# A change to a kernel

A Trainium2 kernel in Tile for eight cores. Each change is traced through the code before it is run; then its result is given, and at the end why.

## The inputs

From the reference program:

~~~python
kernel_name = 'mk_decoder_preln_d1_seqx_r4_ea51df'
~~~

The reference program's inputs, by name, type and shape, before any split over the cores:

~~~text
x: bfloat16 [4, 1024, 256]
ctx_1024: bfloat16 [4, 64, 256]
L0_attn_W_qkv: bfloat16 [256, 768]
L0_attn_b_qkv: bfloat16 [768]
L0_attn_W_out: bfloat16 [256, 256]
L0_attn_b_out: bfloat16 [256]
L0_xattn_Wq: bfloat16 [256, 256]
L0_xattn_bq: bfloat16 [256]
L0_xattn_Wk: bfloat16 [256, 256]
L0_xattn_bk: bfloat16 [256]
L0_xattn_Wv: bfloat16 [256, 256]
L0_xattn_bv: bfloat16 [256]
L0_xattn_Wo: bfloat16 [256, 256]
L0_xattn_bo: bfloat16 [256]
L0_ffn_W_fc: bfloat16 [1024, 256]
L0_ffn_ln_w: bfloat16 [1024]
L0_ffn_ln_b: bfloat16 [1024]
L0_ffn_W_proj: bfloat16 [256, 1024]
~~~

## The kernel

This version passes the check below.

~~~python
import numpy as np
import concourse.bass as bass
from concourse import mybir
F32 = mybir.dt.float32
BF16 = mybir.dt.bfloat16
ACTF = mybir.ActivationFunctionType
ALU = mybir.AluOpType
AXX = mybir.AxisListType.X
P = 128
E = 256
H = 16
D = 16
HID = 1024
LN_EPS = 1e-5
ALL8 = ("core_a", "core_b", "hbm")
def input_shard_spec():
    return {
        "x": (("core_a", "core_b"), "hbm", None),
        "ctx_1024": (("core_a", "core_b"), None, None),
        "L0_ffn_W_fc": (ALL8, None),
        "L0_ffn_W_proj": (None, ALL8),
        "L0_ffn_ln_w": (ALL8,),
        "L0_ffn_ln_b": (ALL8,),
    }
def peer(arm, src_rank, dst_rank):
    from concourse.libnrt import PhysicalAddress, get_dma_mask_from_physical, logical_to_physical_core_id
    base = arm.logical - arm.logical % 8
    src = logical_to_physical_core_id(base + src_rank, arm.node_id_4)
    dst = logical_to_physical_core_id(base + dst_rank, arm.node_id_4)
    pa = PhysicalAddress.from_phys(dst, node_id=arm.node_id_4)
    return pa.pnc, pa.rid, get_dma_mask_from_physical(src, dst)
def kernel(tc, ins, outs):
    from contextlib import ExitStack
    with ExitStack() as st:
        build(tc, ins, outs[0], st)
def build(tc, ins, out, st):
    nc = tc.nc
    V, A, T, G = nc.vector, nc.scalar, nc.tensor, nc.gpsimd
    cpool = st.enter_context(tc.tile_pool(name="const", bufs=1))
    wpool = st.enter_context(tc.tile_pool(name="work", bufs=2))
    ppool = st.enter_context(tc.tile_pool(name="probs", bufs=8))
    psS = st.enter_context(tc.tile_pool(name="psS", bufs=2, space=bass.MemoryType.PSUM))
    psO = st.enter_context(tc.tile_pool(name="psO", bufs=1, space=bass.MemoryType.PSUM))
    psX = st.enter_context(tc.tile_pool(name="psX", bufs=1, space=bass.MemoryType.PSUM))
    psM = st.enter_context(tc.tile_pool(name="psM", bufs=2, space=bass.MemoryType.PSUM))
    def misc(shape, dt=F32):
        return psM.tile(shape, dt, name="misc")
    def bigp(shape):
        return psS.tile(shape, F32, name="S")
    def const(shape, dt, name):
        return cpool.tile(shape, dt, name=name)
    A.preload_act_table_set("natural_log_exp_and_others")
    xv = ins["x"][0].rearrange("(p t) d -> p t d", t=4)
    xt = [const([P, n, E], BF16, f"xt{i}") for i, n in enumerate((1, 1, 2))]
    xs = [xt[0][:, 0, :], xt[1][:, 0, :], xt[2][:, 0, :], xt[2][:, 1, :]]
    hm = np.zeros((P, 136), np.float32)
    hm[:, :128] = np.eye(P)
    for p in range(P):
        hm[p, 128 + p // 16] = 1.0
    import ml_dtypes
    cst_d = nc.inline_tensor(hm.astype(ml_dtypes.bfloat16), name="cst_d")
    cst = const([P, 136], BF16, "cst")
    ident = cst[:, 0:128]
    wq = ins["L0_attn_W_qkv"][:, :].rearrange("(k p) n -> p k n", p=P)
    wqkv = [const([P, 2, E], BF16, f"wqkv{i}") for i in range(3)]
    rows = const([1, 3, E], BF16, "rows")
    nc.sync.dma_start(out=xt[0][:], in_=xv[:, 0:1, :])
    A.dma_start(out=wqkv[0][:], in_=wq[:, :, 0:256])
    nc.sync.dma_start(out=cst[:], in_=cst_d[:, :])
    bqc = const([P, 2], BF16, "bqc")
    A.dma_start(out=bqc[:], in_=ins["L0_attn_b_qkv"][0:256].rearrange("(c p) -> p c", p=P))
    nc.sync.dma_start(out=xt[1][:], in_=xv[:, 1:2, :])
    A.dma_start(out=wqkv[1][:], in_=wq[:, :, 256:512])
    nc.sync.dma_start(out=xt[2][:], in_=xv[:, 2:4, :])
    nc.sync.dma_start(out=wqkv[2][:], in_=wq[:, :, 512:768])
    epsc = const([P, 1], F32, "epsc")
    V.memset(epsc[:], LN_EPS)
    mhalf = const([P, 2], F32, "mhalf")
    V.memset(mhalf[:], -0.5)
    ones_row = const([1, P], BF16, "ones_row")
    V.memset(ones_row[:], 1.0)
    ones_b = const([P, P], BF16, "ones_b")
    V.memset(ones_b[:], 1.0)
    ones_f = const([P, P], F32, "ones_f")
    V.memset(ones_f[:], 1.0)
    scr = const([P, 512], BF16, "scr")
    V.memset(scr[:], 0.0)
    b2row = const([P, E], BF16, "b2row")
    V.memset(b2row[:], 0.0)
    bqf = const([P, 2], F32, "bqf")
    KV = [const([P, 2, 528], BF16, f"KV{g}") for g in range(4)]
    for g in range(2):
        V.memset(KV[g][:, :, 256:528].rearrange("p s (h e) -> p s h e", e=17)[:, :, :, 16:17], 16.0)
    def Kap(t, c):
        return KV[t // 2][:, t % 2, c * P:(c + 1) * P]
    def Vap(t):
        return KV[t // 2][:, t % 2, 256:528].rearrange("p (h e) -> p h e", e=17)
    mask8 = const([P, 8, P], BF16, "mask8")
    xnT = [const([P, 2, P], BF16, f"xnT{u}") for u in range(4)]
    Qm = [const([P, 2, 8, P], BF16, f"Qm{u}") for u in range(4)]
    QT = [const([P, 2, P], BF16, f"QT{u}") for u in range(4)]
    def rstd_pool(var, n):
        ve = wpool.tile([P, n], F32, name="ln_ve")
        V.tensor_scalar(ve[:], var, LN_EPS, None, ALU.add)
        rs = wpool.tile([P, n], F32, name="ln_rs")
        G.tensor_tensor(rs[:], ve[:], mhalf[:, :n], ALU.pow)
        return rs
    def stats(t, mv):
        bs = wpool.tile([P, 6], F32, name="u_bs")
        V.bn_stats(bs[:], xs[t])
        V.bn_aggr(mv, bs[:])
    def rstd_act(mv, n):
        lg = wpool.tile([P, n], F32, name="u_lg")
        A.activation(lg[:], mv, ACTF.Ln, bias=epsc[:])
        rs = wpool.tile([P, n], F32, name="u_rs")
        A.activation(rs[:], lg[:], ACTF.Exp, scale=-0.5)
        return rs
    def unit_norm(t, mean, rs):
        xn = wpool.tile([P, E], BF16, name="u_xn")
        V.tensor_scalar(xn[:], xs[t], mean, rs, ALU.subtract, ALU.mult)
        return xn
    def unit_T(t, xn):
        tp = misc([P, 2, P], BF16)
        for k in range(2):
            T.transpose(tp[:, k, :], xn[:, k * P:(k + 1) * P], ident)
        V.tensor_copy(xnT[t][:], tp[:])
    def unit_q(t, q):
        for c in range(2):
            for k in range(2):
                T.matmul(q[:, c * P:(c + 1) * P], lhsT=wqkv[0][:, k, c * P:(c + 1) * P], rhs=xnT[t][:, k, :],
                         start=(k == 0), stop=(k == 1))
    def unit_k(t, kk):
        for c in range(2):
            for k in range(2):
                T.matmul(kk[:, c * P:(c + 1) * P], lhsT=wqkv[1][:, k, c * P:(c + 1) * P], rhs=xnT[t][:, k, :],
                         start=(k == 0), stop=(k == 1))
    def unit_v(t):
        v = misc([P, E])
        for k in range(2):
            T.matmul(v[:], lhsT=xnT[t][:, k, :], rhs=wqkv[2][:, k, :], start=(k == 0), stop=(k == 1))
        V.tensor_copy(Vap(t)[:, :, 0:16], v[:].rearrange("p (h d) -> p h d", d=16))
    def qmask(u, c, j):
        hs = slice(j * 4, j * 4 + 4)
        V.tensor_tensor(Qm[u][:, c, hs, :], QT[u][:, c, :].unsqueeze(1).to_broadcast([P, 4, P]),
                        mask8[:, hs, :], ALU.mult)
    def load_w(name):
        t = const([P, 2, E], BF16, "w_" + name)
        nc.sync.dma_start(out=t[:], in_=ins[name][:, :].rearrange("(k p) n -> p k n", p=P))
        return t
    fcs = const([P, E], BF16, "fcs")
    nc.sync.dma_start(out=fcs[:], in_=ins["L0_ffn_W_fc"][:, :])
    pjs = const([P, 2, P], BF16, "pjs")
    nc.sync.dma_start(out=pjs[:], in_=ins["L0_ffn_W_proj"][:, :].rearrange("(k p) h -> p k h", p=P))
    wout = load_w("L0_attn_W_out")
    ctxt = const([64, E], BF16, "ctxt")
    nc.sync.dma_start(out=ctxt[:], in_=ins["ctx_1024"][0])
    wk2 = load_w("L0_xattn_Wk")
    wq2 = load_w("L0_xattn_Wq")
    wv2 = load_w("L0_xattn_Wv")
    wo2 = load_w("L0_xattn_Wo")
    cols = const([P, 6], BF16, "cols")
    lnwb = const([P, 2], BF16, "lnwb")
    G.dma_start(out=cols[:, 0:2], in_=ins["L0_attn_b_qkv"][512:768].rearrange("(c p) -> p c", p=P))
    G.dma_start(out=rows[:, 1, :], in_=ins["L0_attn_b_out"][:].unsqueeze(0))
    G.dma_start(out=lnwb[:, 0:1], in_=ins["L0_ffn_ln_w"][:].unsqueeze(1))
    G.dma_start(out=lnwb[:, 1:2], in_=ins["L0_ffn_ln_b"][:].unsqueeze(1))
    def late_loads():
        G.dma_start(out=cols[:, 2:4], in_=ins["L0_xattn_bv"][:].rearrange("(c p) -> p c", p=P))
        G.dma_start(out=cols[:, 4:6], in_=ins["L0_xattn_bq"][:].rearrange("(c p) -> p c", p=P))
        G.dma_start(out=rows[:, 2, :], in_=ins["L0_xattn_bo"][:].unsqueeze(0))
    W = {}
    def transpose_w(src, name):
        dst = const([P, 2, E], BF16, name)
        tp = misc([P, 2, E], BF16)
        for o in range(2):
            for k in range(2):
                T.transpose(tp[:, k, o * P:(o + 1) * P], src[:, o, k * P:(k + 1) * P], ident)
        V.tensor_copy(dst[:], tp[:])
        return dst
    def prep_x():
        lr = const([P, 2, P], BF16, "lr")
        sc = const([P, 2], F32, "bsc")
        V.tensor_scalar(sc[:], cols[:, 0:2], 1.0 / 16.0, None, ALU.mult)
        for k in range(2):
            V.tensor_scalar(lr[:, k, :], ones_b[:], sc[:, k:k + 1], None, ALU.mult)
        yield
        bp = misc([P, E])
        for k in range(2):
            T.matmul(bp[:], lhsT=lr[:, k, :], rhs=wout[:, k, :], start=(k == 0), stop=False)
        T.matmul(bp[:], lhsT=ones_row[:], rhs=rows[:, 1, :], start=False, stop=True)
        b1 = const([P, E], F32, "b1")
        V.tensor_copy(b1[:], bp[:])
        W["b1"] = b1
        yield
        ctxT = const([P, 2, 2, 64], BF16, "ctxT")
        ctp = misc([P, 2, 64], BF16)
        for k in range(2):
            T.transpose(ctp[:, k, :], ctxt[:, k * P:(k + 1) * P], cst[0:64, 0:64])
        V.tensor_copy(ctxT[:], ctp[:].unsqueeze(2).to_broadcast([P, 2, 2, 64]))
        yield
        wkT = transpose_w(wk2, "wkT")
        yield
        K2m = const([P, 2, 8, 64], BF16, "K2m")
        k2 = misc([P, 2, 64])
        for c in range(2):
            for k in range(2):
                T.matmul(k2[:, c, :], lhsT=wkT[:, k, c * P:(c + 1) * P], rhs=ctxT[:, k, 0, :],
                         start=(k == 0), stop=(k == 1))
        k2s = const([P, 2, 64], BF16, "k2s")
        V.tensor_copy(k2s[:], k2[:])
        for c in range(2):
            V.tensor_tensor(K2m[:, c], k2s[:, c, :].unsqueeze(1).to_broadcast([P, 8, 64]),
                            mask8[:, :, 0:64], ALU.mult)
            yield
        W["A"] = const([P, 2, 2, 512], BF16, "A2")
        for c in range(2):
            for k in range(2):
                ap = misc([P, 512])
                T.matmul(ap[:], lhsT=wq2[:, c, k * P:(k + 1) * P], rhs=K2m[:, c].rearrange("p h m -> p (h m)"),
                         start=True, stop=True)
                V.tensor_copy(W["A"][:, k, c, :], ap[:])
                yield
        W["Aok"] = 1
        cb = misc([P, 8])
        for pr in range(8):
            c, g = pr // 4, pr % 4
            T.matmul(cb[:, pr:pr + 1], lhsT=K2m[:, c, 2 * g:2 * g + 2, :], rhs=cols[:, 4 + c:5 + c],
                     start=True, stop=True)
        cbs = const([P, 8], F32, "cbs")
        V.tensor_copy(cbs[:], cb[:])
        yield
        wvT = transpose_w(wv2, "wvT")
        yield
        ecb = const([P, 8], F32, "ecb")
        A.activation(ecb[:], cbs[:], ACTF.Exp, scale=0.25)
        yield
        v2 = misc([P, E])
        for k in range(2):
            T.matmul(v2[:], lhsT=ctxT[:, k, :, :], rhs=wvT[:, k, :], start=(k == 0), stop=(k == 1))
        v2v = v2[:].rearrange("p (pr two d) -> p pr two d", two=2, d=16)
        for i in range(2):
            hs = slice(64 * i, 64 * i + 64)
            V.tensor_tensor(V2x[hs, :, i, 0:16], v2v[hs, :, i, :],
                            ecb[hs].unsqueeze(2).to_broadcast([64, 8, 16]), ALU.mult)
            V.tensor_copy(V2x[hs, :, i, 16:17], ecb[hs].unsqueeze(2))
        yield
        W["woT"] = transpose_w(wo2, "woT")
        yield
        bp = misc([1, E])
        for k in range(2):
            T.matmul(bp[:], lhsT=cols[:, 2 + k:3 + k], rhs=W["woT"][:, k, :], start=(k == 0), stop=False)
        T.matmul(bp[:], lhsT=ones_row[0:1, 0:1], rhs=rows[:, 2, :], start=False, stop=True)
        V.tensor_copy(b2row[0:1, :], bp[:])
        W["b2"] = b2row
        yield
    V2x = const([P, 8, 2, 17], BF16, "V2x")
    xb = const([P, 4, E], BF16, "xb")
    asum = const([P, 2], F32, "asum")
    gall = const([P, 8, 2], F32, "gall")
    wsh = const([P, 770], BF16, "wsh")
    wts = const([P, 8, 770], BF16, "wts")
    lnwf = const([P, 2], F32, "lnwf")
    def prep_pool():
        G.memset(V2x[:], 0.0)
        G.memset(wsh[:, 512:513], 1.0)
        G.memset(wsh[:, 513:514], -1.0)
        G.tensor_copy(lnwf[:], lnwb[:])
        yield
        while "b1" not in W:
            yield
        for t in range(4):
            G.tensor_tensor(xb[:, t, :], xs[t], W["b1"][:], ALU.add)
            yield
        W["xb"] = 1
    def prep_f(cc):
        V.tensor_reduce(asum[:, 0:1], fcs[:], AXX, ALU.add, apply_absolute_value=True)
        V.tensor_reduce(asum[:, 1:2], pjs[:].rearrange("p a b -> p (a b)"), AXX, ALU.add, apply_absolute_value=True)
        cc.remote_dma_broadcast_einops(gall[:].rearrange("p r w -> p r w"), asum[:], remote_sem=cc.sems[2],
                                       repeat="R p f -> S p R f")
        cc.wait_inc(cc.sems[2], 16, acquire=[gall[:]])
        for _ in range(14):
            yield
        gsum = const([P, 2], F32, "gsum")
        V.tensor_reduce(gsum[:], gall[:].rearrange("p r w -> p w r"), AXX, ALU.add)
        yield
        gm = misc([P, 2])
        T.matmul(gm[:], lhsT=ones_f[:], rhs=gsum[:], start=True, stop=True)
        thr = const([P, 2, 2], F32, "thr")
        V.tensor_scalar(thr[:, :, 0], gm[:], 1.0 / (HID * E), 1e-6, ALU.mult, ALU.add)
        V.tensor_scalar(thr[:, :, 1], thr[:, :, 0], -0.5, None, ALU.mult)
        V.tensor_scalar(thr[:, :, 0], thr[:, :, 0], 0.5, None, ALU.mult)
        yield
        tern = []
        for wi, w in enumerate((fcs[:], pjs[:].rearrange("p a b -> p (a b)"))):
            ta = const([P, E], BF16, f"ta{wi}")
            tb = const([P, E], BF16, f"tb{wi}")
            V.tensor_scalar(ta[:], w, thr[:, wi, 1:2], 1.0, ALU.is_ge, ALU.subtract)
            V.tensor_scalar(tb[:], w, thr[:, wi, 0:1], None, ALU.is_gt)
            V.tensor_tensor(tb[:], tb[:], ta[:], ALU.add)
            tern.append(tb)
            yield
        yield
        tp = misc([P, 2, 2, P], BF16)
        for wi in range(2):
            for k in range(2):
                T.transpose(tp[:, wi, k, :], tern[wi][:, k * P:(k + 1) * P], ident)
        V.tensor_copy(wsh[:, 0:256], tp[:, 0])
        wp0 = const([P, E], BF16, "wp0")
        V.tensor_copy(wp0[:], tp[:, 1])
        yield
        G.tensor_scalar(wsh[:, 256:512], wp0[:], lnwf[:, 0:1], None, ALU.mult)
        G.tensor_scalar(wsh[:, 514:770], wp0[:], lnwf[:, 1:2], None, ALU.mult)
        cc.remote_dma_broadcast_einops(wts[:], wsh[:], remote_sem=cc.sems[3], repeat="R p f -> S p R f")
        cc.wait_inc(cc.sems[3], 16, acquire=[wts[:]])
        for _ in range(24):
            yield
        for nm, o in (("cs", 256), ("c0", 514)):
            cs = misc([P, E])
            for t in range(8):
                T.matmul(cs[:], lhsT=ones_b[:], rhs=wts[:, t, o:o + 256], start=(t == 0), stop=(t == 7))
                if t % 2 == 1:
                    yield
            W[nm] = const([P, E], F32, nm + "f")
            V.tensor_copy(W[nm][:], cs[:])
            yield
    def normalise(O):
        Ov = O[:, 0:272].rearrange("p (h e) -> p h e", e=17)
        r = wpool.tile([P, H], F32, name="rl")
        V.reciprocal(r[:], Ov[:, :, 16])
        ao = wpool.tile([P, E], BF16, name="ao")
        V.tensor_tensor(ao[:].rearrange("p (h d) -> p h d", d=16), Ov[:, :, 0:16],
                        r[:].unsqueeze(2).to_broadcast([P, H, D]), ALU.mult)
        return ao
    def evac(dst, src, tail):
        if tail:
            A.activation(dst, src, ACTF.Copy)
        else:
            V.tensor_copy(dst, src)
    def transpose_act(src, name, tail):
        tp = misc([P, 2, P], BF16)
        for k in range(2):
            T.transpose(tp[:, k, :], src[:, k * P:(k + 1) * P], ident)
        dst = wpool.tile([P, 2, P], BF16, name=name)
        evac(dst[:], tp[:], tail)
        return dst
    def ln_stats(src):
        bs = wpool.tile([P, 6], F32, name="c_bs")
        mv = wpool.tile([P, 2], F32, name="c_mv")
        V.bn_stats(bs[:], src)
        V.bn_aggr(mv[:], bs[:])
        return mv, rstd_pool(mv[:, 1:2], 1)
    def ln_norm(src, mv, rs):
        xn = wpool.tile([P, E], BF16, name="c_xn")
        V.tensor_scalar(xn[:], src, mv[:, 0:1], rs[:], ALU.subtract, ALU.mult)
        return xn
    xn3T = [const([P, 2, P], BF16, f"xn3T{b}") for b in range(4)]
    x2c = [const([P, E], F32, f"x2c{b}") for b in range(4)]
    yout = [const([P, E], BF16, f"yout{b}") for b in range(4)]
    def chain(b, O):
        ao = normalise(O)
        yield
        aoT = transpose_act(ao, "aoT", False)
        while "xb" not in W:
            yield
        yield
        X = psX.tile([P, E], F32, name="X")
        T.matmul(X[:], lhsT=ident, rhs=xb[:, b, :], start=True, stop=False, skip_group_check=True)
        for k in range(2):
            T.matmul(X[:], lhsT=aoT[:, k, :], rhs=wout[:, k, :], start=False, stop=(k == 1), skip_group_check=True)
        mv, rs = ln_stats(X[:])
        yield
        xn = ln_norm(X[:], mv, rs)
        yield
        yield
        xn2T = transpose_act(xn, "xn2T", False)
        while "Aok" not in W or "b2" not in W:
            yield
        yield
        W["x", b] = (xn2T, X)
        while ("O2", b) not in W:
            yield
        ao2 = normalise(W["O2", b])
        yield
        ao2T = transpose_act(ao2, "ao2T", False)
        yield
        for k in range(2):
            T.matmul(X[:], lhsT=ao2T[:, k, :], rhs=W["woT"][:, k, :], start=False, stop=(k == 1),
                     skip_group_check=True)
        mv, rs = ln_stats(X[:])
        yield
        xn3 = ln_norm(X[:], mv, rs)
        V.tensor_copy(x2c[b][:], X[:])
        yield
        yield
        tp = misc([P, 2, P], BF16)
        for k in range(2):
            T.transpose(tp[:, k, :], xn3[:, k * P:(k + 1) * P], ident)
        V.tensor_copy(xn3T[b][:], tp[:])
        yield
    def add_c0(b):
        G.tensor_tensor(x2c[b][:], x2c[b][:], W["c0"][:], ALU.add)
    def tail_chain():
        b = 3
        hidden(0)
        gelu(0)
        ao = normalise(Ob[b])
        aoT = transpose_act(ao, "aoT", False)
        hidden(1, range(0, 4))
        X = psX.tile([P, E], F32, name="X")
        T.matmul(X[:], lhsT=ident, rhs=xb[:, b, :], start=True, stop=False, skip_group_check=True)
        for k in range(2):
            T.matmul(X[:], lhsT=aoT[:, k, :], rhs=wout[:, k, :], start=False, stop=(k == 1), skip_group_check=True)
        mv, rs = ln_stats(X[:])
        hidden(1, range(4, 8))
        gelu(1)
        y_stat(0)
        y_main(0, range(0, 4))
        xn = ln_norm(X[:], mv, rs)
        xn2T = transpose_act(xn, "xn2T", False)
        W["x", b] = (xn2T, X)
        sm0, rs0 = y_rs(0)
        y_main(0, range(4, 8))
        x_S(b, 0)
        pt0 = x_exp(b, 0)
        x_S(b, 1)
        pt1 = x_exp(b, 1)
        y_fin(0, y_mid(0, sm0), rs0)
        send([0], 4)
        y_stat(1)
        x_PV(b, 0, pt0)
        x_PV(b, 1, pt1)
        hidden(2)
        gelu(2)
        ao2 = normalise(W["O2", b])
        ao2T = transpose_act(ao2, "ao2T", False)
        sm1, rs1 = y_rs(1)
        for k in range(2):
            T.matmul(X[:], lhsT=ao2T[:, k, :], rhs=W["woT"][:, k, :], start=False, stop=(k == 1),
                     skip_group_check=True)
        mv, rs = ln_stats(X[:])
        y_main(1)
        y_stat(2)
        xn3 = ln_norm(X[:], mv, rs)
        tp = misc([P, 2, P], BF16)
        for k in range(2):
            T.transpose(tp[:, k, :], xn3[:, k * P:(k + 1) * P], ident)
        V.tensor_copy(xn3T[b][:], tp[:])
        y_fin(1, y_mid(1, sm1), rs1)
        send([1], 5)
        hidden(3, range(0, 4))
        hidden(3, range(4, 8))
        gelu(3)
        sm2, rs2 = y_rs(2)
        y_main(2)
        V.tensor_tensor(x2c[b][:], X[:], W["c0"][:], ALU.add)
        y_fin(2, y_mid(2, sm2), rs2)
        send([2], 6)
        y_stat(3)
        y_main(3)
        sm3, rs3 = y_rs(3)
        y_fin(3, y_mid(3, sm3), rs3)
        send([3], 7)
    def x_S(b, hf):
        xn2T, X = W["x", b]
        S = bigp([P, 4, P])
        for j in range(4):
            for k in range(2):
                T.matmul(S[:, j, :], lhsT=W["A"][:, k, hf, j * P:(j + 1) * P], rhs=xn2T[:, k, :],
                         start=(k == 0), stop=(k == 1))
        if hf == 1:
            T.matmul(X[:], lhsT=ones_b[:], rhs=W["b2"][:], start=False, stop=False, skip_group_check=True)
        Stile["x", b, hf] = S
    def x_exp(b, hf):
        pt = wpool.tile([P, 4, P], BF16, name="pt2")
        A.activation(pt[:], Stile.pop(("x", b, hf))[:], ACTF.Exp, scale=0.25)
        return pt
    def x_PV(b, hf, pt):
        if hf == 0:
            W["O2t", b] = misc([P, 512])
        O2 = W["O2t", b]
        for j in range(4):
            pr = hf * 4 + j
            T.matmul(O2[:, pr * 34:(pr + 1) * 34], lhsT=pt[:, j, :], rhs=V2x[:, pr, :, :],
                     start=(pr == 0), stop=True, skip_group_check=True)
        if hf == 1:
            W["O2", b] = O2
    Gt, yS, yP, yM = {}, {}, {}, {}
    def hidden(b, ts=range(8)):
        if (b, ts[0] // 4) not in yS:
            yS[b, ts[0] // 4] = S = bigp([P, 8, P])
            if len(ts) == 8 or ts[0] == 0 and b == 1:
                yS[b, 1] = S
        S = yS[b, ts[0] // 4]
        for t in ts:
            for k in range(2):
                T.matmul(S[:, t, :], lhsT=wts[:, t, k * P:(k + 1) * P], rhs=xn3T[b][:, k, :],
                         start=(k == 0), stop=(k == 1))
    def gelu(b):
        g = Gt[b] = const([P, 8, P], BF16, f"G{b}")
        for hf in range(2):
            hs = slice(hf * 4, hf * 4 + 4)
            A.activation(g[:, hs, :], yS[b, hf][:, hs, :], ACTF.Gelu)
    def y_stat(b):
        y = yP[b] = misc([P, 130])
        g = Gt[b]
        for t in range(8):
            T.matmul(y[:, 0:128], lhsT=g[:, t, :], rhs=g[:, t, :], start=(t == 0), stop=(t == 7),
                     skip_group_check=True)
            T.matmul(y[:, 128:130], lhsT=g[:, t, :], rhs=wts[:, t, 512:514], start=False, stop=(t == 7),
                     skip_group_check=True)
    def y_main(b, ts=range(8)):
        if b not in yM:
            yM[b] = psO.tile([P, 512], F32, name="O")
        g = Gt[b]
        for t in ts:
            T.matmul(yM[b][:, 0:256], lhsT=g[:, t, :], rhs=wts[:, t, 256:512], start=(t == 0), stop=(t == 7),
                     skip_group_check=True)
    def y_rs(b):
        y = yP[b]
        dg = wpool.tile([P, P], F32, name="dg")
        sm = wpool.tile([P, 3], F32, name="sm")
        V.tensor_scalar(sm[:, 0:2], y[:, 128:130], 1.0 / HID, None, ALU.mult)
        V.scalar_tensor_tensor(dg[:], y[:, 0:128], 1.0 / HID, ident, ALU.mult, ALU.mult, accum_out=sm[:, 2:3])
        var = wpool.tile([P, 1], F32, name="var")
        V.scalar_tensor_tensor(var[:], sm[:, 0:1], sm[:, 1:2], sm[:, 2:3], ALU.mult, ALU.add)
        return sm, rstd_pool(var[:], 1)
    def y_mid(b, sm):
        tt = wpool.tile([P, E], F32, name="tt")
        V.scalar_tensor_tensor(tt[:], W["cs"][:], sm[:, 1:2], yM[b][:, 0:256], ALU.mult, ALU.add)
        return tt
    def y_fin(b, tt, rs):
        V.scalar_tensor_tensor(yout[b][:], tt[:], rs[:], x2c[b][:], ALU.mult, ALU.add)
    every = [const([P, 7, E], BF16, f"every{b}") for b in range(4)]
    ov = out[:, :, :].flatten_outer_dims().rearrange("(r p t) d -> p r t d", r=8, t=4)
    def send(blocks, sem):
        cc = W["cc"]
        for arm in tc.SwitchCoreId([mybir.EngineType.Pool, mybir.EngineType.SP], n=128):
            r = arm.logical % 8
            if r == 0:
                for b in blocks:
                    nc.sync.dma_start(out=ov[:, 0, b, :], in_=yout[b][:])
                n = len(blocks) * sum(bin(peer(arm, s, 0)[2]).count("1") for s in range(1, 8))
                cc.wait_inc(cc.sems[sem], n, acquire=[every[b][:] for b in blocks])
                for b in blocks:
                    nc.sync.dma_start(out=ov[:, 1:8, b, :], in_=every[b][:])
            else:
                pid, rid, mask = peer(arm, r, 0)
                for b in blocks:
                    cc.remote_dma(every[b][:, r - 1, :], yout[b][:], remote_sem=cc.sems[sem],
                                  pid=pid, routing_id=rid, dma_engine_mask=mask)
    tiles = [(b, kb, c) for b in range(4) for kb in range(8) for c in range(2)]
    Stile = {}
    Ob = {}
    def emit_S(i):
        b, kb, c = tiles[i]
        S = bigp([P, 2, 512])
        for g in range(2):
            T.matmul(S[:, g, :], lhsT=Kap(kb, c),
                     rhs=Qm[b][:, c, 4 * g:4 * g + 4].rearrange("p h q -> p (h q)"), start=True, stop=True)
        Stile[i] = S
    def emit_exp(i):
        pt = ppool.tile([P, 8, P], BF16, name="pt")
        A.activation(pt[:].rearrange("p h q -> p (h q)"), Stile.pop(i)[:].rearrange("p g n -> p (g n)"), ACTF.Exp)
        return pt
    def emit_PV(i, pt):
        b, kb, c = tiles[i]
        if b not in Ob:
            Ob[b] = psO.tile([P, 512], F32, name="O")
        first, last = i % 16 == 0, i % 16 >= 14
        for j in range(8):
            h = c * 8 + j
            T.matmul(Ob[b][:, h * 17:h * 17 + 17], lhsT=pt[:, j, :], rhs=Vap(kb)[:, h, :],
                     start=(first and j == 0), stop=last, skip_group_check=True)
    def step(g):
        try:
            next(g)
            return True
        except StopIteration:
            return False
    class Lane:
        def __init__(self):
            self.q = []
        def add(self, g):
            self.q.append(g)
        def pump(self, n):
            while self.q and n > 0:
                if step(self.q[0]):
                    n -= 1
                else:
                    self.q.pop(0)
        def run(self):
            while self.q:
                self.pump(1)
    def qmasks(u):
        for c in range(2):
            for j in range(2):
                qmask(u, c, j)
                yield
    def qpart(t):
        q = misc([P, E])
        unit_q(t, q)
        for c in range(2):
            V.tensor_scalar(QT[t][:, c, :], q[:, c * P:(c + 1) * P], bqf[:, c:c + 1], None, ALU.add)
    def kpart(t):
        kk = misc([P, E])
        unit_k(t, kk)
        V.tensor_copy(KV[t // 2][:, t % 2, 0:256], kk[:])
    def startup():
        wu = bigp([P, 2, 512])
        for i in range(7):
            T.matmul(wu[:, i % 2, :], lhsT=scr[:, 0:128], rhs=scr[:], start=True, stop=True)
        G.tensor_copy(mask8[:], cst[:, 128:136].unsqueeze(2).to_broadcast([P, 8, P]))
        mv = const([P, 4, 2], F32, "mv")
        stats(0, mv[:, 0, :])
        rs0 = rstd_act(mv[:, 0, 1:2], 1)
        V.tensor_copy(bqf[:], bqc[:])
        xn0 = unit_norm(0, mv[:, 0, 0:1], rs0[:])
        stats(1, mv[:, 1, :])
        rs1 = rstd_act(mv[:, 1, 1:2], 1)
        unit_T(0, xn0)
        q = misc([P, E])
        unit_q(0, q)
        for c in range(2):
            A.activation(QT[0][:, c, :], q[:, c * P:(c + 1) * P], ACTF.Identity, bias=bqf[:, c:c + 1])
        kk = misc([P, E])
        unit_k(0, kk)
        stats(2, mv[:, 2, :])
        stats(3, mv[:, 3, :])
        A.activation(KV[0][:, 0, 0:256], kk[:], ACTF.Copy)
        rs = rstd_act(mv[:, 2:4, 1], 2)
        qmask(0, 0, 0)
        qmask(0, 0, 1)
        xn1 = unit_norm(1, mv[:, 1, 0:1], rs1[:])
        emit_S(0)
        qmask(0, 1, 0)
        qmask(0, 1, 1)
        unit_T(1, xn1)
        kk = misc([P, E])
        unit_k(1, kk)
        emit_S(1)
        xn2 = unit_norm(2, mv[:, 2, 0:1], rs[:, 0:1])
        V.tensor_copy(KV[0][:, 1, 0:256], kk[:])
        xn3 = unit_norm(3, mv[:, 3, 0:1], rs[:, 1:2])
        unit_T(2, xn2)
        return xn3
    def units(cc, xn3):
        unit_v(0)
        kpart(2)
        yield
        unit_T(3, xn3)
        unit_v(1)
        pair_send(cc, 0)
        yield
        kpart(3)
        yield
        unit_v(2)
        yield
        unit_v(3)
        pair_send(cc, 1)
        late_loads()
        yield
        for t in (1, 2, 3):
            qpart(t)
            yield
    def pair_send(cc, g):
        for arm in tc.SwitchCoreId([ENG.Pool], n=128):
            r = arm.logical % 8
            pid, rid, mask = peer(arm, r, r ^ 1)
            cc.remote_dma(KV[2 + g][:].rearrange("p s n -> p (s n)"), KV[g][:].rearrange("p s n -> p (s n)"),
                          remote_sem=cc.sems[g], pid=pid, routing_id=rid, dma_engine_mask=mask)
            cc.wait_inc(cc.sems[g], bin(peer(arm, r ^ 1, r)[2]).count("1"), acquire=[KV[2 + g][:]])
    ENG = mybir.EngineType
    shared = [KV[2], KV[3], gall, wts] + every
    with tc.collective(replica_groups=[list(range(8))], shared_outs=[e[:] for e in shared], sems=8) as cc:
        with tc.manual_schedule(engines={ENG.PE, ENG.Activation, ENG.DVE, ENG.Pool}):
            la, lb, lp = Lane(), Lane(), Lane()
            la.add(units(cc, startup()))
            la.add(qmasks(1))
            lp.add(prep_pool())
            pf = prep_f(cc)
            lb.add(prep_x())
            stream = []
            for i in range(64):
                stream.append(("t", i))
                if i >= 16 and i % 16 in (8, 9):
                    stream.append(("x", i // 16 - 1, i % 16 - 8))
            def j_S(job):
                if job[0] == "t":
                    emit_S(job[1])
                else:
                    while ("x", job[1]) not in W:
                        for l in (la, lb, lp):
                            l.pump(1)
                    x_S(job[1], job[2])
            def j_PV(prev):
                if prev is None:
                    return
                job, pt = prev
                if job[0] == "x":
                    x_PV(job[1], job[2], pt)
                    return
                i = job[1]
                emit_PV(i, pt)
                if i % 16 == 15 and i < 63:
                    la.run()
                    la.add(chain(i // 16, Ob[i // 16]))
            prev = None
            W["cc"] = cc
            for n, job in enumerate(stream):
                i = job[1]
                is_t = job[0] == "t"
                pt = emit_exp(i) if is_t else x_exp(i, job[2])
                if n + 2 < len(stream):
                    j_S(stream[n + 2])
                j_PV(prev)
                prev = (job, pt)
                if not is_t:
                    continue
                la.pump(1)
                if i >= 8:
                    lb.pump(1)
                if i >= 9:
                    step(pf)
                if i >= 6:
                    lp.pump(1)
                if i in (26, 42):
                    qm = qmasks(2 + (i - 26) // 16)
                if 26 <= i < 31 or 42 <= i < 47:
                    step(qm)
            for l in (la, lb, lp):
                l.run()
            while step(pf):
                pass
            j_PV(prev)
            for b in range(3):
                add_c0(b)
            tail_chain()
~~~

## The check

Each version is built for the chip and then run in the instruction-level simulator with its race detector on. The run must end, and the outputs must be finite and agree with the reference within bounds. A version can fail by a data race, a semaphore race, a deadlock, NaN or inf, wrong values, a read of memory that it has not written, or a refusal by the build. The simulator fills memory that was never written with NaN and refuses most reads of bytes that still belong to an earlier tile. Tile gives a tile its slot at its first write; tiles of one tag take their slots in the order in which the code first writes them, while other ready work may be reordered; a deadlock over slots is found when the kernel is built.

## Change 1, to the kernel above

~~~diff
--- before.py
+++ after.py
@@ -183,7 +183,7 @@
         V.tensor_scalar(sc[:], cols[:, 0:2], 1.0 / 16.0, None, ALU.mult)
         for k in range(2):
             V.tensor_scalar(lr[:, k, :], ones_b[:], sc[:, k:k + 1], None, ALU.mult)
-        yield
+        yield 0, .5, 2
         bp = misc([P, E])
         for k in range(2):
             T.matmul(bp[:], lhsT=lr[:, k, :], rhs=wout[:, k, :], start=(k == 0), stop=False)
@@ -191,15 +191,15 @@
         b1 = const([P, E], F32, "b1")
         V.tensor_copy(b1[:], bp[:])
         W["b1"] = b1
-        yield
+        yield .4, .33, 1
         ctxT = const([P, 2, 2, 64], BF16, "ctxT")
         ctp = misc([P, 2, 64], BF16)
         for k in range(2):
             T.transpose(ctp[:, k, :], ctxt[:, k * P:(k + 1) * P], cst[0:64, 0:64])
         V.tensor_copy(ctxT[:], ctp[:].unsqueeze(2).to_broadcast([P, 2, 2, 64]))
-        yield
+        yield .25, .2, 1
         wkT = transpose_w(wk2, "wkT")
-        yield
+        yield .26, .33, 1
         K2m = const([P, 2, 8, 64], BF16, "K2m")
         k2 = misc([P, 2, 64])
         for c in range(2):
@@ -208,10 +208,11 @@
                          start=(k == 0), stop=(k == 1))
         k2s = const([P, 2, 64], BF16, "k2s")
         V.tensor_copy(k2s[:], k2[:])
+        yield .16, .15, 1
         for c in range(2):
             V.tensor_tensor(K2m[:, c], k2s[:, c, :].unsqueeze(1).to_broadcast([P, 8, 64]),
                             mask8[:, :, 0:64], ALU.mult)
-            yield
+            yield 0, .34, 1
         W["A"] = const([P, 2, 2, 512], BF16, "A2")
         for c in range(2):
             for k in range(2):
@@ -219,7 +220,7 @@
                 T.matmul(ap[:], lhsT=wq2[:, c, k * P:(k + 1) * P], rhs=K2m[:, c].rearrange("p h m -> p (h m)"),
                          start=True, stop=True)
                 V.tensor_copy(W["A"][:, k, c, :], ap[:])
-                yield
+                yield .26, .6, 1
         W["Aok"] = 1
         cb = misc([P, 8])
         for pr in range(8):
@@ -228,12 +229,12 @@
                      start=True, stop=True)
         cbs = const([P, 8], F32, "cbs")
         V.tensor_copy(cbs[:], cb[:])
-        yield
+        yield .3, .07, 1
         wvT = transpose_w(wv2, "wvT")
-        yield
+        yield .26, .33, 1
         ecb = const([P, 8], F32, "ecb")
         A.activation(ecb[:], cbs[:], ACTF.Exp, scale=0.25)
-        yield
+        yield 0, 0, 1
         v2 = misc([P, E])
         for k in range(2):
             T.matmul(v2[:], lhsT=ctxT[:, k, :, :], rhs=wvT[:, k, :], start=(k == 0), stop=(k == 1))
@@ -243,16 +244,17 @@
             V.tensor_tensor(V2x[hs, :, i, 0:16], v2v[hs, :, i, :],
                             ecb[hs].unsqueeze(2).to_broadcast([64, 8, 16]), ALU.mult)
             V.tensor_copy(V2x[hs, :, i, 16:17], ecb[hs].unsqueeze(2))
-        yield
+        W["V2ok"] = 1
+        yield .26, .7, 1
         W["woT"] = transpose_w(wo2, "woT")
-        yield
+        yield .26, .33, 1
         bp = misc([1, E])
         for k in range(2):
             T.matmul(bp[:], lhsT=cols[:, 2 + k:3 + k], rhs=W["woT"][:, k, :], start=(k == 0), stop=False)
         T.matmul(bp[:], lhsT=ones_row[0:1, 0:1], rhs=rows[:, 2, :], start=False, stop=True)
         V.tensor_copy(b2row[0:1, :], bp[:])
         W["b2"] = b2row
-        yield
+        yield .35, .33, 1
     V2x = const([P, 8, 2, 17], BF16, "V2x")
     xb = const([P, 4, E], BF16, "xb")
     asum = const([P, 2], F32, "asum")
@@ -265,12 +267,12 @@
         G.memset(wsh[:, 512:513], 1.0)
         G.memset(wsh[:, 513:514], -1.0)
         G.tensor_copy(lnwf[:], lnwb[:])
-        yield
+        yield 0, 0, 1
         while "b1" not in W:
-            yield
+            yield 0, 0, 1
         for t in range(4):
             G.tensor_tensor(xb[:, t, :], xs[t], W["b1"][:], ALU.add)
-            yield
+            yield 0, 0, 1
         W["xb"] = 1
     def prep_f(cc):
         V.tensor_reduce(asum[:, 0:1], fcs[:], AXX, ALU.add, apply_absolute_value=True)
@@ -278,18 +280,17 @@
         cc.remote_dma_broadcast_einops(gall[:].rearrange("p r w -> p r w"), asum[:], remote_sem=cc.sems[2],
                                        repeat="R p f -> S p R f")
         cc.wait_inc(cc.sems[2], 16, acquire=[gall[:]])
-        for _ in range(14):
-            yield
+        yield 0, .7, 14
         gsum = const([P, 2], F32, "gsum")
         V.tensor_reduce(gsum[:], gall[:].rearrange("p r w -> p w r"), AXX, ALU.add)
-        yield
+        yield 0, .1, 1
         gm = misc([P, 2])
         T.matmul(gm[:], lhsT=ones_f[:], rhs=gsum[:], start=True, stop=True)
         thr = const([P, 2, 2], F32, "thr")
         V.tensor_scalar(thr[:, :, 0], gm[:], 1.0 / (HID * E), 1e-6, ALU.mult, ALU.add)
         V.tensor_scalar(thr[:, :, 1], thr[:, :, 0], -0.5, None, ALU.mult)
         V.tensor_scalar(thr[:, :, 0], thr[:, :, 0], 0.5, None, ALU.mult)
-        yield
+        yield .1, .4, 1
         tern = []
         for wi, w in enumerate((fcs[:], pjs[:].rearrange("p a b -> p (a b)"))):
             ta = const([P, E], BF16, f"ta{wi}")
@@ -298,8 +299,7 @@
             V.tensor_scalar(tb[:], w, thr[:, wi, 0:1], None, ALU.is_gt)
             V.tensor_tensor(tb[:], tb[:], ta[:], ALU.add)
             tern.append(tb)
-            yield
-        yield
+            yield 0, .6, 2
         tp = misc([P, 2, 2, P], BF16)
         for wi in range(2):
             for k in range(2):
@@ -307,22 +307,21 @@
         V.tensor_copy(wsh[:, 0:256], tp[:, 0])
         wp0 = const([P, E], BF16, "wp0")
         V.tensor_copy(wp0[:], tp[:, 1])
-        yield
+        yield .26, .4, 1
         G.tensor_scalar(wsh[:, 256:512], wp0[:], lnwf[:, 0:1], None, ALU.mult)
         G.tensor_scalar(wsh[:, 514:770], wp0[:], lnwf[:, 1:2], None, ALU.mult)
         cc.remote_dma_broadcast_einops(wts[:], wsh[:], remote_sem=cc.sems[3], repeat="R p f -> S p R f")
         cc.wait_inc(cc.sems[3], 16, acquire=[wts[:]])
-        for _ in range(24):
-            yield
+        yield 0, 0, 16
         for nm, o in (("cs", 256), ("c0", 514)):
             cs = misc([P, E])
             for t in range(8):
                 T.matmul(cs[:], lhsT=ones_b[:], rhs=wts[:, t, o:o + 256], start=(t == 0), stop=(t == 7))
-                if t % 2 == 1:
-                    yield
+                if t < 7:
+                    yield .13, 0, 1
             W[nm] = const([P, E], F32, nm + "f")
             V.tensor_copy(W[nm][:], cs[:])
-            yield
+            yield .13, .33, 1
     def normalise(O):
         Ov = O[:, 0:272].rearrange("p (h e) -> p h e", e=17)
         r = wpool.tile([P, H], F32, name="rl")
@@ -356,47 +355,60 @@
     xn3T = [const([P, 2, P], BF16, f"xn3T{b}") for b in range(4)]
     x2c = [const([P, E], F32, f"x2c{b}") for b in range(4)]
     yout = [const([P, E], BF16, f"yout{b}") for b in range(4)]
-    def chain(b, O):
-        ao = normalise(O)
-        yield
+    def chain(b):
+        ao = normalise(Ob[b])
+        yield 0, .6, 1
         aoT = transpose_act(ao, "aoT", False)
+        yield .13, .2, 1
         while "xb" not in W:
-            yield
-        yield
+            yield 0, 0, 1
         X = psX.tile([P, E], F32, name="X")
         T.matmul(X[:], lhsT=ident, rhs=xb[:, b, :], start=True, stop=False, skip_group_check=True)
         for k in range(2):
             T.matmul(X[:], lhsT=aoT[:, k, :], rhs=wout[:, k, :], start=False, stop=(k == 1), skip_group_check=True)
         mv, rs = ln_stats(X[:])
-        yield
+        yield .4, .5, 1
         xn = ln_norm(X[:], mv, rs)
-        yield
-        yield
+        yield 0, .45, 2
         xn2T = transpose_act(xn, "xn2T", False)
-        while "Aok" not in W or "b2" not in W:
-            yield
-        yield
-        W["x", b] = (xn2T, X)
-        while ("O2", b) not in W:
-            yield
+        yield .13, .2, 1
+        while "Aok" not in W:
+            yield 0, 0, 1
+        pts = []
+        for hf in range(2):
+            x_S(b, hf, xn2T, range(0, 2))
+            yield .26, 0, 1
+            x_S(b, hf, xn2T, range(2, 4))
+            yield .26, 0, 1
+            pts.append(x_exp(b, hf))
+            yield -.25, 0, hf
+        while "V2ok" not in W:
+            yield 0, 0, 1
+        for hf in range(2):
+            x_PV(b, hf, pts[hf])
+        yield .2, 0, 1
         ao2 = normalise(W["O2", b])
-        yield
+        yield 0, .6, 1
         ao2T = transpose_act(ao2, "ao2T", False)
-        yield
+        yield .13, .2, 1
+        while "b2" not in W:
+            yield 0, 0, 1
+        x_proj(X, ao2T)
+        mv, rs = ln_stats(X[:])
+        yield .4, .5, 1
+        xn3 = ln_norm(X[:], mv, rs)
+        V.tensor_copy(x2c[b][:], X[:])
+        yield 0, .8, 2
+        tp = misc([P, 2, P], BF16)
+        for k in range(2):
+            T.transpose(tp[:, k, :], xn3[:, k * P:(k + 1) * P], ident)
+        V.tensor_copy(xn3T[b][:], tp[:])
+        yield .13, .2, 1
+    def x_proj(X, ao2T):
+        T.matmul(X[:], lhsT=ones_b[:], rhs=W["b2"][:], start=False, stop=False, skip_group_check=True)
         for k in range(2):
             T.matmul(X[:], lhsT=ao2T[:, k, :], rhs=W["woT"][:, k, :], start=False, stop=(k == 1),
                      skip_group_check=True)
-        mv, rs = ln_stats(X[:])
-        yield
-        xn3 = ln_norm(X[:], mv, rs)
-        V.tensor_copy(x2c[b][:], X[:])
-        yield
-        yield
-        tp = misc([P, 2, P], BF16)
-        for k in range(2):
-            T.transpose(tp[:, k, :], xn3[:, k * P:(k + 1) * P], ident)
-        V.tensor_copy(xn3T[b][:], tp[:])
-        yield
     def add_c0(b):
         G.tensor_tensor(x2c[b][:], x2c[b][:], W["c0"][:], ALU.add)
     def tail_chain():
@@ -417,12 +429,11 @@
         y_main(0, range(0, 4))
         xn = ln_norm(X[:], mv, rs)
         xn2T = transpose_act(xn, "xn2T", False)
-        W["x", b] = (xn2T, X)
         sm0, rs0 = y_rs(0)
         y_main(0, range(4, 8))
-        x_S(b, 0)
+        x_S(b, 0, xn2T)
         pt0 = x_exp(b, 0)
-        x_S(b, 1)
+        x_S(b, 1, xn2T)
         pt1 = x_exp(b, 1)
         y_fin(0, y_mid(0, sm0), rs0)
         send([0], 4)
@@ -434,24 +445,24 @@
         ao2 = normalise(W["O2", b])
         ao2T = transpose_act(ao2, "ao2T", False)
         sm1, rs1 = y_rs(1)
-        for k in range(2):
-            T.matmul(X[:], lhsT=ao2T[:, k, :], rhs=W["woT"][:, k, :], start=False, stop=(k == 1),
-                     skip_group_check=True)
+        x_proj(X, ao2T)
         mv, rs = ln_stats(X[:])
         y_main(1)
         y_stat(2)
+        tt1 = y_mid(1, sm1)
+        y_main(2, range(0, 4))
         xn3 = ln_norm(X[:], mv, rs)
         tp = misc([P, 2, P], BF16)
         for k in range(2):
             T.transpose(tp[:, k, :], xn3[:, k * P:(k + 1) * P], ident)
         V.tensor_copy(xn3T[b][:], tp[:])
-        y_fin(1, y_mid(1, sm1), rs1)
+        y_main(2, range(4, 8))
+        y_fin(1, tt1, rs1)
         send([1], 5)
         hidden(3, range(0, 4))
         hidden(3, range(4, 8))
         gelu(3)
         sm2, rs2 = y_rs(2)
-        y_main(2)
         V.tensor_tensor(x2c[b][:], X[:], W["c0"][:], ALU.add)
         y_fin(2, y_mid(2, sm2), rs2)
         send([2], 6)
@@ -460,16 +471,14 @@
         sm3, rs3 = y_rs(3)
         y_fin(3, y_mid(3, sm3), rs3)
         send([3], 7)
-    def x_S(b, hf):
-        xn2T, X = W["x", b]
-        S = bigp([P, 4, P])
-        for j in range(4):
+    def x_S(b, hf, xn2T, js=range(4)):
+        if js[0] == 0:
+            Stile["x", b, hf] = misc([P, 4, P])
+        S = Stile["x", b, hf]
+        for j in js:
             for k in range(2):
                 T.matmul(S[:, j, :], lhsT=W["A"][:, k, hf, j * P:(j + 1) * P], rhs=xn2T[:, k, :],
                          start=(k == 0), stop=(k == 1))
-        if hf == 1:
-            T.matmul(X[:], lhsT=ones_b[:], rhs=W["b2"][:], start=False, stop=False, skip_group_check=True)
-        Stile["x", b, hf] = S
     def x_exp(b, hf):
         pt = wpool.tile([P, 4, P], BF16, name="pt2")
         A.activation(pt[:], Stile.pop(("x", b, hf))[:], ACTF.Exp, scale=0.25)
@@ -571,31 +580,41 @@
             h = c * 8 + j
             T.matmul(Ob[b][:, h * 17:h * 17 + 17], lhsT=pt[:, j, :], rhs=Vap(kb)[:, h, :],
                      start=(first and j == 0), stop=last, skip_group_check=True)
-    def step(g):
-        try:
-            next(g)
-            return True
-        except StopIteration:
-            return False
     class Lane:
+        def __init__(self, gen, start=0, force=False):
+            self.gen, self.ready, self.force, self.live = gen, start, force, True
+        def step(self):
+            try:
+                c = next(self.gen)
+                return c
+            except StopIteration:
+                self.live = False
+                return None
+    class Side:
         def __init__(self):
-            self.q = []
-        def add(self, g):
-            self.q.append(g)
-        def pump(self, n):
-            while self.q and n > 0:
-                if step(self.q[0]):
-                    n -= 1
-                else:
-                    self.q.pop(0)
-        def run(self):
-            while self.q:
-                self.pump(1)
+            self.lanes, self.pe, self.dve = [], 0.5, 1.0
+        def pump(self, i):
+            self.pe = min(self.pe + 0.18, 0.30)
+            self.dve = min(self.dve + 0.85, 1.0)
+            for l in self.lanes:
+                while l.live and l.ready <= i and (l.force or (self.pe > 0 and self.dve > 0)):
+                    c = l.step()
+                    if c is not None:
+                        self.pe -= c[0]
+                        self.dve -= c[1]
+                        l.ready = i + c[2]
+            self.lanes = [l for l in self.lanes if l.live]
+        def drain(self):
+            while self.lanes:
+                for l in self.lanes:
+                    if l.step() is None:
+                        break
+                self.lanes = [l for l in self.lanes if l.live]
     def qmasks(u):
         for c in range(2):
             for j in range(2):
                 qmask(u, c, j)
-                yield
+                yield 0, .34, 1
     def qpart(t):
         q = misc([P, E])
         unit_q(t, q)
@@ -646,22 +665,23 @@
     def units(cc, xn3):
         unit_v(0)
         kpart(2)
-        yield
+        yield .52, .66, 1
         unit_T(3, xn3)
         unit_v(1)
         pair_send(cc, 0)
-        yield
+        yield .4, .5, 1
         kpart(3)
-        yield
+        yield .26, .33, 1
         unit_v(2)
-        yield
+        yield .26, .33, 1
         unit_v(3)
         pair_send(cc, 1)
         late_loads()
-        yield
-        for t in (1, 2, 3):
-            qpart(t)
-            yield
+        yield .26, .33, 1
+    def qlane(u):
+        qpart(u)
+        yield .26, .5, 1
+        yield from qmasks(u)
     def pair_send(cc, g):
         for arm in tc.SwitchCoreId([ENG.Pool], n=128):
             r = arm.logical % 8
@@ -673,65 +693,34 @@
     shared = [KV[2], KV[3], gall, wts] + every
     with tc.collective(replica_groups=[list(range(8))], shared_outs=[e[:] for e in shared], sems=8) as cc:
         with tc.manual_schedule(engines={ENG.PE, ENG.Activation, ENG.DVE, ENG.Pool}):
-            la, lb, lp = Lane(), Lane(), Lane()
-            la.add(units(cc, startup()))
-            la.add(qmasks(1))
-            lp.add(prep_pool())
-            pf = prep_f(cc)
-            lb.add(prep_x())
-            stream = []
-            for i in range(64):
-                stream.append(("t", i))
-                if i >= 16 and i % 16 in (8, 9):
-                    stream.append(("x", i // 16 - 1, i % 16 - 8))
-            def j_S(job):
-                if job[0] == "t":
-                    emit_S(job[1])
-                else:
-                    while ("x", job[1]) not in W:
-                        for l in (la, lb, lp):
-                            l.pump(1)
-                    x_S(job[1], job[2])
-            def j_PV(prev):
-                if prev is None:
-                    return
-                job, pt = prev
-                if job[0] == "x":
-                    x_PV(job[1], job[2], pt)
-                    return
-                i = job[1]
+            side = Side()
+            W["cc"] = cc
+            un = Lane(units(cc, startup()), 0, True)
+            side.lanes = [un, Lane(prep_pool(), 6, True), Lane(qlane(1), 5, True), Lane(qlane(2), 20),
+                          Lane(qlane(3), 36), Lane(prep_x(), 6)]
+            pf = Lane(prep_f(cc), 9)
+            side.lanes.append(pf)
+            pvq = []
+            def pv():
+                i, pt = pvq.pop(0)
                 emit_PV(i, pt)
                 if i % 16 == 15 and i < 63:
-                    la.run()
-                    la.add(chain(i // 16, Ob[i // 16]))
-            prev = None
-            W["cc"] = cc
-            for n, job in enumerate(stream):
-                i = job[1]
-                is_t = job[0] == "t"
-                pt = emit_exp(i) if is_t else x_exp(i, job[2])
-                if n + 2 < len(stream):
-                    j_S(stream[n + 2])
-                j_PV(prev)
-                prev = (job, pt)
-                if not is_t:
-                    continue
-                la.pump(1)
-                if i >= 8:
-                    lb.pump(1)
-                if i >= 9:
-                    step(pf)
-                if i >= 6:
-                    lp.pump(1)
-                if i in (26, 42):
-                    qm = qmasks(2 + (i - 26) // 16)
-                if 26 <= i < 31 or 42 <= i < 47:
-                    step(qm)
-            for l in (la, lb, lp):
-                l.run()
-            while step(pf):
-                pass
-            j_PV(prev)
+                    l = Lane(chain(i // 16), i + 3)
+                    side.dve -= l.step()[1]
+                    side.lanes.insert(len(side.lanes) - (pf.live and i < 40), l)
+            for i in range(64):
+                pvq.append((i, emit_exp(i)))
+                if i + 2 < 64:
+                    emit_S(i + 2)
+                if i % 16 == 0 and i > 0:
+                    pv()
+                elif i % 16 >= 2 or i < 16 and i > 0:
+                    for _ in range(2 if len(pvq) > 2 else 1):
+                        pv()
+                side.pump(i)
+            while pvq:
+                pv()
+            side.drain()
             for b in range(3):
                 add_c0(b)
             tail_chain()
~~~

### Trace

1. The diff, in order.
- `prep_x`, `prep_pool`, `prep_f`: each `yield` now carries (PE cost, DVE cost, delay). One yield is added after `k2s`, `W["V2ok"]` is new, and the `cs`/`c0` loop yields after each matmul but the last.
- `chain(b)`: reads `Ob[b]`; does `x_S`, `x_exp` and `x_PV` itself. It holds `X` (psX, bufs=1) and opens `misc` tiles (psM, bufs=2).
- `x_proj`: now adds the `b2` matmul to `X`. `tail_chain` uses it, and moves `y_main(2)` and `y_mid(1)`.
- `x_S`: its tile moves from tag `S` to `misc`, with a `js` range.
- `Lane`/`Side`: cost-budgeted scheduling replaces fixed pumps.
- `units`, `qlane`: Q projection and masks get lanes of their own.
- The driver: a `pvq` queue, lanes with start indices, `drain`.

2. Banks: psS 2×2, psO 1, psX 1, psM 2 make 8. `misc([P, 4, P])` in F32 is 2048 bytes, one bank, so nothing grows.

3. PV queue. At i=1 it holds [0,1] and pops 0; the lag is one. At i=16 one `pv()` pops 15 and creates chain 0, whose first step is `normalise(Ob[0])`. At i=17 none; at i=18 the queue holds 16, 17, 18 and two pop. `Ob[1]` in psO is thus first written after `Ob[0]` is read. Chains 1 and 2 arise at i=32 and 48. Lanes start at `i + 3` with i the tile index: 18, 34, 50.

4. K and V producers. `un` is forced and steps at i=0..4: `kpart(2)` at 0, `kpart(3)` at 2. `emit_S(4)` comes at i=2 and `emit_S(6)` at i=4. `unit_v(2)` at 3 and `unit_v(3)` at 4 precede PV 4 (i=5) and PV 6 (i=7). Closed.

5. Is each `Qm` written before its S? The budget must be run: `self.pe = min(self.pe + 0.18, 0.30)`, a step when pe>0 and dve>0, lanes in the order un, pool, q1, q2, q3, px, chains 0 and 1, pf.
- i=0..4: pe after un is -.22, -.44, -.52, -.60, -.68. q1 is forced at 5: -.76. Its masks come at 6..9, before `emit_S(16)` at i=14.
- i=10: pe .14; px first step, pf first step (pf ready at 24).
- i=12: px `b1`, pe -.10. i=13: ctxT, -.17. i=14: .01, wkT, -.25. i=16: .11, k2, -.05. i=17, 18: K2m. The pool finishes `xb` at 17.
- i=18: chain 0 aoT, pe .17. i=19: px's first A, .04, then chain 0 writes `X` and takes .4: -.36.
- i=21 is about zero; by i=22 at the latest q2 steps, and at i=23 pe before stepping is .10 either way. px A at 23, 24, 26. q2's masks end by 27, before `emit_S(32)` at i=30.

6. Onward, to see how long chain 0 holds `X`.
- i=27: pe .04, px cb, -.26. i=29: .10, wvT, -.16. i=30: .02, px ecb, chain 0 `ln_norm` (ready 32), pf gsum.
- i=31: .20, px v2 and `V2ok`, -.06. i=32: .12, woT, -.14. i=33: .04, b2, -.31.
- i=35: .05, chain 0 xn2T, -.08. i=36: .10, q3, -.16. i=37: .02, q3 mask, chain 0 `x_S(0)` first half, -.24.
- i=39: .12, q3 mask, second half, -.14.
- i=40: .04, q3 mask; chain 0 `x_exp` yields `-.25, 0, hf` with hf=0, so pe .29 and it goes on: `x_S(1)` first half, .03. Chain 1, ready since 34, now steps: aoT, -.10, ready 41.
- i=41: .08, q3's last mask (before `emit_S(48)` at 46); chain 0 second half, -.18.
- i=42 is about zero; i=43 at the latest: chain 0 does its second `x_exp`, whose yield adds .25 and sets it ready one index later.

7. Does chain 1 get past its next step in that same pump? pe is about .25 to .43, dve is positive, chain 1 is ready, and `while "xb" not in W` is false since i=17. So it runs `X = psX.tile([P, E], F32, name="X")` and `T.matmul(X[:], lhsT=ident, rhs=xb[:, b, :], start=True, ...)` with b=1.

8. Where is chain 0's `X` then? Its last uses are `x_proj(X, ao2T)`, `ln_stats(X[:])`, `ln_norm` and `V.tensor_copy(x2c[b][:], X[:])`, all still to be emitted, after x_PV, `normalise` and ao2T, from index 43 or 44 on. psX has one slot. Tile releases it only after all accessors of chain 0's tile.

9. Could that wait be satisfied? All lanes run inside `tc.manual_schedule(engines={ENG.PE, ...})`, so PE issues in the written order. Chain 1's first matmul on `X` waits for the release; the release needs chain 0's `x_proj`, which stands later on PE. The Trainium skill's page on the tensor engine states matmuls start and end in program order. The cycle is PE: X(1) → release X(0) → x_proj(0) → behind X(1). The before version avoided this: one `Lane` ran a chain to its end before the next, and `la.run()` preceded `la.add(chain(...))`. No line of `Side` keeps chains apart.

10. Is the result sensitive to rounding at i=21 or 42? At 21 the pe on entry to 23 is .10 in both cases. At 42 a positive value merely moves the same two steps one index earlier, with pe .25. The overlap remains.

11. `misc` slots. pf's `cs` and one chain's `x_S` or `O2` can be open together, using both slots; each lane closes its own before opening its next, so that pair alone closes. Two chains open with pf would make a third, a further risk of the same kind. In `drain` lanes alternate step by step, so chain 2 beside an unfinished chain would meet psX likewise.

12. Other places. `x_proj` puts `b2` into `X` with `start=False` after the first group set the bits, so it accumulates; sums are as before. `V2x` is zeroed by the pool at i=6, before px fills it at 31. `yM[2]` in the tail is first written after `tt1 = y_mid(1, sm1)` reads `yM[1]`; psO is free. No fault there.

13. Weighing. Values, Q masks and KV order hold by the indices above. The single psX slot claimed by chain 1 around i=43 while chain 0 still needs it is fixed by the written order, not by timing. The forecast is a slot deadlock found at the build.

Verdict before the run: it deadlocks (chance of passing: 8 in 100).

### Result

The version deadlocked.

~~~text
concourse.bass_interp.DeadlockException: Deadlock detected!
Tile X_1608 (needed by I-1609, InstMatmult from kernel.py::366) is waiting for a slot of tag 'X' (without tag= or offset=, a tile's tag is its name) of pool 'psX' (bufs=1); all of that tag's slots are held by X_1173.
If the tiles on a line above must be live at the same time, raise bufs= for their tag or give some of them another tag.
Core 0, ins I-1610, InstMatmult from kernel.py::368 deadlocked waiting for instruction I-1609, InstMatmult from kernel.py::366 to start in instruction I-1610
Core 0, ins I-1611, InstMatmult from kernel.py::368 deadlocked waiting for instruction I-1610, InstMatmult from kernel.py::368 to start in instruction I-1611
Core 0, ins I-1614, InstBNStats from kernel.py::348 deadlocked waiting for instruction I-1611, InstMatmult from kernel.py::368 to complete in instruction I-1614
Core 0, ins I-1615, InstBNStatsAggregate from kernel.py::349 deadlocked waiting for instruction I-1614, InstBNStats from kernel.py::348 to complete in instruction I-1615
Core 0, ins I-1617, InstTensorScalarPtr from kernel.py::104 deadlocked waiting for instruction I-1615, InstBNStatsAggregate from kernel.py::349 to complete in instruction I-1617
Core 0, ins I-1619, InstTensorTensor from kernel.py::106 deadlocked waiting for instruction I-1617, InstTensorScalarPtr from kernel.py::104 to complete in instruction I-1619
Core 0, ins I-1621, InstMatmult from kernel.py::288 deadlocked waiting for instruction I-1611, InstMatmult from kernel.py::368 to start in instruction I-1621
Core 0, ins I-1623, InstTensorScalarPtr from kernel.py::290 deadlocked waiting for instruction I-1621, InstMatmult from kernel.py::288 to complete in instruction I-1623
Core 0, ins I-1623, InstTensorScalarPtr from kernel.py::290 deadlocked waiting for instruction I-1617, InstTensorScalarPtr from kernel.py::104 to start in instruction I-1623
Core 0, ins I-1624, InstTensorScalarPtr from kernels/tile_own_c5f2f26db71
~~~

## Trying a fix

Steps 7 to 9 found it: X_1608 is the later chain's X, waiting in I-1609 for psX's one slot, held by X_1173, the earlier chain's. Chains need a hand-over; placed before aoT, it also keeps two chains' misc holds from meeting prep_f's, step 11's risk.

~~~diff
--- before.py
+++ after.py
@@ -359,4 +359,6 @@
         ao = normalise(Ob[b])
         yield 0, .6, 1
+        while b > 0 and ("Xfree", b - 1) not in W:
+            yield 0, 0, 1
         aoT = transpose_act(ao, "aoT", False)
         yield .13, .2, 1
@@ -399,4 +401,5 @@
         xn3 = ln_norm(X[:], mv, rs)
         V.tensor_copy(x2c[b][:], X[:])
+        W["Xfree", b] = 1
         yield 0, .8, 2
         tp = misc([P, 2, P], BF16)
~~~

Each later X now follows the earlier chain's last read in written order, while normalise still frees Ob at once. Recounted, chain 0 opens its second ao at index 44, before chain 2's ao at 48, so two ao slots suffice. prep_f opens cs only in drain, where one chain can hold one more misc tile. px and q3 end before that. The main risk is a slot or numeric fault hidden behind the first one. Chance of passing: 88 in 100.

The patched version passed the check.

The run confirms that the order now builds and the values agree; it was not run on a chip. The patch cures the fault. It gives up a little overlap: the slot alone needs the wait only before `X = psX.tile`, while the patch also holds back the later chain's `aoT` transposes. Whether that earlier place is needed for `misc` is not proven, and a second `X` slot would exceed the eight PSUM banks.

## Why change 1 failed

The deciding rule comes from the code and the message: under `tc.manual_schedule` PE follows the written order, so with `bufs=1` no use that the release of one tile needs may stand behind the next tile's first write, either on the same engine or through what it waits for. Here `x_proj` of the earlier chain stood behind it on PE. Before the change, one `Lane` ran a chain to its end, and `la.run()` came before `la.add(chain(...))`. In the changed code `while "xb" not in W` holds nothing back once `xb` is built.

On a chip. The build stops while the instructions are being ordered, so no program exists and nothing reaches a chip.

The trace in hindsight. The forecast was right, and steps 6 to 9 decided it. The message confirms the tag, the pool and `bufs=1`; it does not number the chains, and the exact index, about 43, is shown by no run.

Step 12 holds at "after the first group set the bits": the first group's matmuls leave the bits of `X`'s columns set, `stop=(k == 1)` clears none of them, and the `start=False` matmuls of `x_proj` therefore add.

Step 11's further doubt, two chains beside `pf` on `misc`, is not settled by the message. In the patched version a later chain opens no `misc` tile until the earlier one has emitted its last read of `X`; after that the earlier chain opens only `tp`, which it closes within the same step. That version builds.

To carry over. When generator lanes that ran one after another are interleaved by a budget, check for each tag, against its number of slots, that no use which must release a slot stands behind the first write that waits for that slot, on the same engine or through other waits. With `bufs=1`, emitting a lane's last use before another lane's first write is enough, where neither stands inside an `If`, loop or block and the other tags pass the same check.
